# # Re-slotting the second half of a step: dense PSUM ring order, the Q/K, V, down, context and output projections, and the sum-of-squares chain across four engines

A Trainium2 kernel in raw Bass, reviewed for correctness before it was run.

## The reference

~~~python
import numpy as np
import jax
import jax.numpy as jnp
def _softmax(x, axis=-1):
    return jax.nn.softmax(x, axis=axis)
def _gelu(x):
    return jax.nn.gelu(x, approximate=True)
def _silu(x):
    return jax.nn.silu(x)
def _sigmoid(x):
    return jax.nn.sigmoid(x)
def _layernorm(x, axis=-1, eps=1e-05):
    m = jnp.mean(x, axis=axis, keepdims=True)
    v = jnp.var(x, axis=axis, keepdims=True)
    return (x - m) / jnp.sqrt(v + eps)
def _scatter_add(tgt, idx, src, axis=0):
    return tgt.at[idx].add(src)
def _segment_sum(src, seg, n):
    return jax.ops.segment_sum(src, seg, n)
kernel_name = 'mk_early_fusion_d1_tok_img1024_r4_9fe0ab'
def setup_inputs(seed: int=0):
    np.random.seed(seed)
    _w = jnp.asarray
    def _rec_inputs():
        import jax
        import jax.numpy as jnp
        _rk = jax.random.key(seed)
        x = -0.000356955 + 1 * jax.random.normal(jax.random.fold_in(_rk, 1), (64, 3, 224, 224), jnp.float32)
        txt = -0.000394971 + 1.15376 * jax.random.normal(jax.random.fold_in(_rk, 2), (64, 32, 256), jnp.float32)
        return (x, txt)
    x, txt = _rec_inputs()
    def _L0_tok_setup():
        import jax, jax.numpy as jnp
        import numpy as np
        PATCH = 16
        H = W = 224
        C = 3
        NP_SIDE = H // PATCH
        NUM_PATCHES = NP_SIDE * NP_SIDE
        PATCH_DIM = C * PATCH * PATCH
        EMBED = 256
        key = jax.random.key(seed)
        k1, k2, k3, k4 = jax.random.split(key, 4)
        B = 128
        raw_pixels = jax.random.normal(k1, (B, C, H, W), dtype=jnp.float32)
        bound = 1.0 / np.sqrt(PATCH_DIM)
        W_embed = jax.random.uniform(k2, (PATCH_DIM, EMBED), minval=-bound, maxval=bound, dtype=jnp.float32)
        b_embed = jax.random.uniform(k3, (EMBED,), minval=-bound, maxval=bound, dtype=jnp.float32)
        pos_embed = jax.random.normal(k4, (1, NUM_PATCHES, EMBED), dtype=jnp.float32)
        return {'raw_pixels': raw_pixels, 'W_embed': W_embed, 'b_embed': b_embed, 'pos_embed': pos_embed}
    _L0_tok_all = _L0_tok_setup()
    _L0_tok_in = {k: v for k, v in _L0_tok_all.items() if k in ('W_embed', 'b_embed', 'pos_embed')}
    del _L0_tok_all
    def _L0_attn_setup():
        import jax, jax.numpy as jnp
        import numpy as np
        NUM_HEADS = 16
        key = jax.random.key(seed)
        ks = jax.random.split(key, 6)
        B, S, D = (2, 512, 256)
        x = jax.random.normal(ks[0], (B, S, D), dtype=jnp.float32)
        scale = 0.02
        Wq = jax.random.normal(ks[1], (D, D), dtype=jnp.float32) * scale
        Wk = jax.random.normal(ks[2], (D, D), dtype=jnp.float32) * scale
        Wv = jax.random.normal(ks[3], (D, D), dtype=jnp.float32) * scale
        Wo = jax.random.normal(ks[4], (D, D), dtype=jnp.float32) * scale
        bo = jax.random.normal(ks[5], (D,), dtype=jnp.float32) * scale
        return {'x': x, 'Wq': Wq, 'Wk': Wk, 'Wv': Wv, 'Wo': Wo, 'bo': bo}
    _L0_attn_all = _L0_attn_setup()
    _L0_attn_in = {k: v for k, v in _L0_attn_all.items() if k in ('Wq', 'Wk', 'Wv', 'Wo', 'bo')}
    del _L0_attn_all
    def _L0_ffn_setup():
        import jax, jax.numpy as jnp
        import numpy as np
        EPS = 1e-08
        def _ternary_linear(x, w):
            alpha = jnp.mean(jnp.abs(w))
            w_t = jnp.sign(w) * (jnp.abs(w) > 0.5 * alpha).astype(w.dtype)
            w_q = w + jax.lax.stop_gradient(w_t - w)
            d = x.shape[-1]
            rms = jnp.sqrt(jnp.sum(x * x, axis=-1, keepdims=True)) / jnp.sqrt(jnp.asarray(d, x.dtype))
            x_norm = x / (rms + EPS)
            return jnp.einsum('bsd,fd->bsf', x_norm, w_q)
        key = jax.random.key(seed)
        k1, k2, k3 = jax.random.split(key, 3)
        d_model, d_ff = (256, 1024)
        B, S = (4, 1024)
        x = jax.random.normal(k1, (B, S, d_model), dtype=jnp.float32)
        w_up = jax.random.normal(k2, (d_ff, d_model), dtype=jnp.float32) * 0.02
        w_down = jax.random.normal(k3, (d_model, d_ff), dtype=jnp.float32) * 0.02
        return {'x': x, 'w_up': w_up, 'w_down': w_down}
    _L0_ffn_all = _L0_ffn_setup()
    _L0_ffn_in = {k: v for k, v in _L0_ffn_all.items() if k in ('w_up', 'w_down')}
    del _L0_ffn_all
    return {'x': x, 'txt': txt, 'L0_tok_W_embed': _L0_tok_in['W_embed'], 'L0_tok_b_embed': _L0_tok_in['b_embed'], 'L0_tok_pos_embed': _L0_tok_in['pos_embed'], 'L0_attn_Wq': _L0_attn_in['Wq'], 'L0_attn_Wk': _L0_attn_in['Wk'], 'L0_attn_Wv': _L0_attn_in['Wv'], 'L0_attn_Wo': _L0_attn_in['Wo'], 'L0_attn_bo': _L0_attn_in['bo'], 'L0_ffn_w_up': _L0_ffn_in['w_up'], 'L0_ffn_w_down': _L0_ffn_in['w_down']}
def reference(x, txt, L0_tok_W_embed, L0_tok_b_embed, L0_tok_pos_embed, L0_attn_Wq, L0_attn_Wk, L0_attn_Wv, L0_attn_Wo, L0_attn_bo, L0_ffn_w_up, L0_ffn_w_down):
    import jax
    import jax.numpy as jnp
    def _L0_tok_ref(raw_pixels, W_embed, b_embed, pos_embed):
        import jax, jax.numpy as jnp
        import numpy as np
        PATCH = 16
        H = W = 224
        C = 3
        NP_SIDE = H // PATCH
        NUM_PATCHES = NP_SIDE * NP_SIDE
        PATCH_DIM = C * PATCH * PATCH
        EMBED = 256
        B = raw_pixels.shape[0]
        patches = raw_pixels.reshape(B, C, NP_SIDE, PATCH, NP_SIDE, PATCH)
        patches = patches.transpose(0, 2, 4, 1, 3, 5).reshape(B, NUM_PATCHES, PATCH_DIM)
        x = jnp.einsum('bnd,de->bne', patches, W_embed) + b_embed
        return x + pos_embed
    def _L0_attn_ref(x, Wq, Wk, Wv, Wo, bo):
        import jax, jax.numpy as jnp
        import numpy as np
        NUM_HEADS = 16
        B, S, D = x.shape
        H = NUM_HEADS
        hd = D // H
        q = (x @ Wq.T).reshape(B, S, H, hd).transpose(0, 2, 1, 3)
        k = (x @ Wk.T).reshape(B, S, H, hd).transpose(0, 2, 1, 3)
        v = (x @ Wv.T).reshape(B, S, H, hd).transpose(0, 2, 1, 3)
        scores = jnp.einsum('bhqd,bhkd->bhqk', q, k) / jnp.sqrt(jnp.float32(hd))
        causal = jnp.triu(jnp.ones((S, S), dtype=bool), k=1)
        scores = jnp.where(causal, -jnp.inf, scores)
        probs = jax.nn.softmax(scores, axis=-1)
        ctx = jnp.einsum('bhqk,bhkd->bhqd', probs, v)
        ctx = ctx.transpose(0, 2, 1, 3).reshape(B, S, D)
        return ctx @ Wo.T + bo
    def _L0_ffn_ref(x, w_up, w_down):
        import jax, jax.numpy as jnp
        import numpy as np
        EPS = 1e-08
        def _ternary_linear(x, w):
            alpha = jnp.mean(jnp.abs(w))
            w_t = jnp.sign(w) * (jnp.abs(w) > 0.5 * alpha).astype(w.dtype)
            w_q = w + jax.lax.stop_gradient(w_t - w)
            d = x.shape[-1]
            rms = jnp.sqrt(jnp.sum(x * x, axis=-1, keepdims=True)) / jnp.sqrt(jnp.asarray(d, x.dtype))
            x_norm = x / (rms + EPS)
            return jnp.einsum('bsd,fd->bsf', x_norm, w_q)
        h = jax.nn.gelu(_ternary_linear(x, w_up), approximate=False)
        return _ternary_linear(h, w_down)
    h = _L0_tok_ref(x, L0_tok_W_embed, L0_tok_b_embed, L0_tok_pos_embed)
    h = jnp.concatenate([h, txt], axis=1)
    h = h + _L0_attn_ref(_layernorm(h, axis=-1), L0_attn_Wq, L0_attn_Wk, L0_attn_Wv, L0_attn_Wo, L0_attn_bo)
    h = h + _L0_ffn_ref(_layernorm(h, axis=-1), L0_ffn_w_up, L0_ffn_w_down)
    return h
_drawn_inputs = setup_inputs
def setup_inputs(seed=0):
    import zlib
    import numpy as np
    out = dict(_drawn_inputs(seed))
    spreads = {}
    factors = {'L0_tok_b_embed': 3.03,
     'L0_attn_Wq': 8.0,
     'L0_attn_Wk': 8.0,
     'L0_attn_Wv': 3.205,
     'L0_attn_Wo': 2.934,
     'L0_attn_bo': 3.027}
    for name, (base, spread) in spreads.items():
        noise = np.random.default_rng([zlib.crc32(name.encode()), seed]).standard_normal(out[name].shape)
        drawn = base * np.exp(spread * noise) if base else spread * noise
        out[name] = jnp.asarray(drawn.astype(out[name].dtype))
    for name, factor in factors.items():
        out[name] = (out[name] * factor).astype(out[name].dtype)
    return out
~~~

## The kernel before

This version passed the check below.

Parts that the change does not touch are left out, as marked.

~~~python
from contextlib import ExitStack
import numpy as np
import concourse.bass as bass
from concourse import mybir
ALU = mybir.AluOpType
ACT = mybir.ActivationFunctionType
AX = mybir.AxisListType
F32 = mybir.dt.float32
F32R = mybir.dt.float32r
F16 = mybir.dt.float16
BF16 = mybir.dt.bfloat16
B, C, SIDE, PATCH = 64, 3, 224, 16
NS = SIDE // PATCH
NPATCH = NS * NS
TXT = 32
S = NPATCH + TXT
R = S // 2
RP1 = NPATCH - R
D, H, HD, FF = 256, 16, 16, 1024
NPAIR = B // 2
T2 = 2 * S
TP = 2 * NPATCH
PROWS = 2 * C * NS
PCOLS = PATCH * SIDE
NFF = FF // 128
NXG = [(0, 5), (5, 10), (10, 14)]
HS = H * S
PAD = 16
VW = 1 + 3 * HD
PARTS = [(0, 0), (0, 1), (0, 2), (1, 0), (1, 1), (2, 0)]
KS = len(PARTS) * HD
KM = KS + 3
EPS = 1e-5
RMS_EPS = 1e-8
NEG = -1e30
DENSE = ([("pix", k) for k in range(6)]
         + [("emb", 0), ("x2t", 0), ("x2t", 1), ("up", 0), ("up", 1), ("up", 2), ("emb", 1), ("ht", 0),
            ("ht", 1), ("up", 3), ("up", 4), ("up", 5), ("up", 6), ("up", 7), ("xt", 0), ("xt", 1),
            ("qk", 0), ("qk", 1), ("dn", 0), ("ss", 0), ("qk", 2), ("qk", 3), ("v", 0), ("v", 1),
            ("dn", 1), ("ct", 0), ("ct", 1), ("o", 0), ("o", 1), ("spare", 0)])
QK_AT = {13: 0, 14: 1, 16: 2, 17: 3}
DOWN_AT = {15: (0, 1), 16: (2, 3), 18: (4, 5), 19: (6, 7)}
EMB_AT = {3: (0, 0), 4: (0, 1), 6: (1, 0), 7: (1, 1)}
UP_AT = {5: (0, 1, 2), 9: (3, 4, 5), 10: (6, 7)}
GELU_AT = {5: (0, 1, 2), 9: (3, 4, 5, 6, 7)}
SQ_AT = {6: (0, 1), 7: (2,), 9: (3,), 10: (4, 5), 11: (6,), 12: (7,)}
ACC_AT = {6: (1,), 8: (2,), 10: (3,), 11: (4, 5), 12: (6,), 13: (7,)}
GLV_AT = {7: (1,), 10: (3,), 11: (5,), 12: (6,), 13: (7,)}
GLP_AT = {7: (0,), 8: (2,), 10: (4,)}
PER = {"pix": 6, "emb": 2, "ct": 2, "up": 8, "o": 2, "ht": 2, "xt": 2, "qk": 4, "v": 2, "ss": 1,
       "dn": 2, "x2t": 2}
LAG = {"pix": 0, "emb": 0, "ht": 0, "xt": 0, "qk": 0, "v": 0, "ct": 2, "o": 2, "x2t": 3, "up": 3,
       "ss": 3, "dn": 3}
NDENSE = len(DENSE)
assert NDENSE % 3 == 0
def build(nc, x, txt, w_embed, b_embed, pos, wqkvo, bo, w_upT, w_downT, out):
    qk_scr = nc.dram_tensor("qk_scr", (2, 2, 2, 3, 2, 128, S), BF16, kind="Internal").ap()
    m_scr = nc.dram_tensor("m_scr", (2, 2, 48, S), BF16, kind="Internal").ap()
    with ExitStack() as ctx:
        def sb(name, shape, dt):
            return ctx.enter_context(nc.sbuf_tensor(name, shape, dt))
        def sem(name):
            return ctx.enter_context(nc.semaphore(name))
        ident = sb("ident", [128, 128], F32)
        identb = sb("identb", [128, 128], BF16)
        cmask = sb("cmask", [128, R], BF16)
        onesb = sb("onesb", [128, 2], BF16)
        posb = sb("posb", [R, 2, D], F32)
        borow = sb("borow", [R, D], F32)
        we = [sb("we_hi", [128, 6, D], F32R), sb("we_lo", [128, 6, D], F32R)]
        wa = [sb("wa_hi", [128, 4, 2, D], F32R), sb("wa_lo", [128, 4, 2, D], F32R)]
        wup = sb("wup", [128, 2, FF], BF16)
        wdn = sb("wdn", [128, NFF, D], BF16)
        tern = sb("tern", [128, 8], F32)
        pix = sb("pix", [PROWS, PCOLS], F32)
# ... lines 76 to 94 left out
        PW = 3 * T2 + PAD
# ... lines 96 to 120 left out
        dense = ctx.enter_context(nc.psum_tensor("dense", [128, 3, 512], F32))
        score = ctx.enter_context(nc.psum_tensor("score", [128, 4, 512], F32))
        pvps = ctx.enter_context(nc.psum_tensor("pvps", [128, 512], F32))
# ... lines 124 to 129 left out
        s_apart = sem("s_apart")
        pe = {n: sem("pe_" + n) for n in ["pix", "emb", "ht", "xt", "qk", "v", "s", "st", "pv", "mt",
                                          "ct", "o", "x2t", "up", "ss", "dn", "init"]}
        a = {n: sem("a_" + n) for n in ["ro", "pix", "emb", "xt", "qk0", "qk1", "v0", "v1", "exp", "mt",
                                        "ct", "x2t", "gelu", "sq", "w", "xn", "xn2"]}
        v = {n: sem("v_" + n) for n in ["pix", "h", "st1", "mv1", "nb", "ve1", "ve2", "rm2", "sc2", "rms", "cx", "xt", "qkr", "vr", "v2",
                                        "max", "m0", "mr", "m1", "m2", "pl", "cu", "ct", "h2", "st2",
                                        "mv2", "nb2", "x2t", "gl", "accl", "ss", "fin", "w"]}
        p = {n: sem("p_" + n) for n in ["mask", "pl", "gl", "qk2", "bo", "rstd1", "pw2", "acc", "ss", "w"]}
        def began(pair):
            return not isinstance(pair, int) or pair >= 0
        def count(per, pair, k):
            return (min(pair, NPAIR - 1) if isinstance(pair, int) else pair) * per + k
        def apart(eng):
            eng.sem_inc(s_apart, 1)
        released = {"pix": v["pix"], "emb": a["emb"], "ht": v["h"], "xt": v["xt"], "qk": v["qkr"],
                    "v": v["vr"], "ct": v["ct"], "o": v["h2"], "x2t": v["x2t"], "up": a["gelu"],
                    "ss": v["ss"], "dn": v["fin"]}
        def live(pair):
            return not isinstance(pair, int) or 0 <= pair < NPAIR
# ... lines 150 to 194 left out
        def _(sp):
# ... lines 196 to 229 left out
            def store_parts(pair, par, k):
                if live(pair):
                    sp.wait_ge(p["qk2"], count(4, pair, k + 1))
                    sp.dma_start(qk_scr[par, k % 2, k // 2].rearrange("c b f s -> f c b s"),
                                 qkp[:, k % 2].rearrange("p c (b s) -> p c b s", b=2)
                                 ).then_inc(s_qks[par][k % 2], 16)
            def store_result(pair, hs, blk):
                if live(pair):
                    sp.wait_ge(v["fin"], count(2, pair, blk + 1))
                    sp.dma_start(out[bass.ds(pair * 2, 2), blk * R:blk * R + R].rearrange("b r d -> r b d"),
                                 h[0:R, hs, 2 * D * blk:2 * D * blk + 2 * D].rearrange(
                                     "p (b d) -> p b d", b=2)).then_inc(s_out, 16)
            def step(t, hs):
                u = hs % 2
                if live(t) and (not isinstance(t, int) or t + 1 < NPAIR):
                    sp.wait_ge(a["ro"], count(2, t, 2))
# ... lines 246 to 248 left out
                if live(t):
# ... lines 250 to 252 left out
                    if began(t - 4):
                        sp.wait_ge(s_out, count(32, t - 4, 32))
                    sp.dma_start(h[RP1:R, hs, 2 * D:4 * D].rearrange("p (b d) -> p b d", b=2),
                                 txt[bass.ds(t * 2, 2)].rearrange("b r d -> r b d")).then_inc(s_txt, 16)
                load_stacks(t - 1, 1 - u, 1, 0)
# ... lines 258 to 260 left out
                store_parts(t, u, 1)
                store_result(t - 3, (hs + 1) % 4, 0)
                store_parts(t, u, 2)
                store_parts(t, u, 3)
                load_stacks(t, u, 0, 0)
                store_result(t - 3, (hs + 1) % 4, 1)
            steps(step, sp)
            sp.wait_ge(s_out, 32 * NPAIR)
        @block.tensor
        def _(eng):
# ... lines 271 to 313 left out
            def to_columns(pair, name, m, src):
# ... lines 315 to 321 left out
                last.then_inc(pe[name], 1)
            def queries_keys(pair, k):
                eng.wait_ge(*emptied(pair, "qk", k))
                ps = bank_of("qk", k)
                if k == 0:
                    eng.wait_ge(v["xt"], count(2, pair, 2))
                for c in range(2):
                    last = three(ps[:, 0:T2], [w[:, k % 2, c, (k // 2) * 128:(k // 2) * 128 + 128] for w in wa],
                                 [q[:, c] for q in aT], c == 0, c == 1)
                last.then_inc(pe["qk"], 1)
            def token_product(pair, name, blk, wi):
                eng.wait_ge(*emptied(pair, name, blk))
                ps = bank_of(name, blk)
# ... lines 335 to 340 left out
            def up(pair, m):
# ... lines 342 to 349 left out
                last.then_inc(pe["up"], 1)
            def sum_squares(pair):
                eng.wait_ge(*emptied(pair, "ss", 0))
                ps = bank_of("ss", 0)
                eng.wait_ge(v["accl"], count(1, pair, 1))
                for j in range(4):
                    c0 = col(j // 2, j % 2)
                    mm(ps[0:R, j:j + 1], hi_view(acc[:, c0:c0 + R]), onesb[:, 0:1], start=True, stop=False)
                    last = mm(ps[0:R, j:j + 1], accl[:, c0:c0 + R], onesb[:, 0:1], start=False, stop=True)
                last.then_inc(pe["ss"], 1)
            def down(pair, blk, part):
                if part == 0:
                    eng.wait_ge(*emptied(pair, "dn", blk))
                    if blk == 0:
                        eng.wait_ge(v["gl"], count(5, pair, 5))
                        eng.wait_ge(p["gl"], count(3, pair, 3))
                b = part // 2
                c0 = col(blk, b)
                ps = bank_of("dn", blk)[0:R, b * D:b * D + D]
                for m in range(4 * (part % 2), 4 * (part % 2) + 4):
                    mm(ps, hi_view(g[:, m, c0:c0 + R]), wdn[:, m], start=(m == 0), stop=False)
                    last = mm(ps, gl[:, m, c0:c0 + R], wdn[:, m], start=False, stop=(m == NFF - 1))
                if part == 3:
                    last.then_inc(pe["dn"], 1)
            def heads_of(n):
                g4, k = divmod(n, 3)
# ... lines 376 to 410 left out
            def weighted_values(pair, par, gi):
# ... lines 412 to 424 left out
                P_, L_ = pr[gi % 2], pl[gi % 2]
# ... lines 426 to 447 left out
            def step(t, hs):
                u = hs % 2
                A, Bm, Cc, Dd = live(t), live(t - 1), live(t - 2), live(t - 3)
                for n in range(24):
                    if Bm and n == 13:
                        maxima_rows(t - 1, 0)
                    scores_columns(t, n)
                    if Bm:
                        scores_rows(t, n)
                    if A and n < 3:
                        pixels(t, 2 * n)
                        pixels(t, 2 * n + 1)
                    if Cc and n == 0:
                        maxima_rows(t - 2, 1)
                    if A and n in EMB_AT:
                        embed(t, *EMB_AT[n])
                    if Dd and n == 4:
                        eng.wait_ge(a["xn2"], count(4, t - 3, 4))
                        to_columns(t - 3, "x2t", 0, xn)
                        to_columns(t - 3, "x2t", 1, xn)
                    if A and n == 8:
                        hidden_rows(t, 0)
                        hidden_rows(t, 1)
                    if Dd:
                        for m in UP_AT.get(n, ()):
                            up(t - 3, m)
                    if A and n == 12:
                        eng.wait_ge(a["xn"], count(4, t, 4))
                        to_columns(t, "xt", 0, xn)
                        to_columns(t, "xt", 1, xn)
                    if A and n in QK_AT and n < 15:
                        queries_keys(t, QK_AT[n])
                    if Dd and n in (15, 16):
                        for part in DOWN_AT[n]:
                            down(t - 3, part // 4, part % 4)
                    if Dd and n == 15:
                        sum_squares(t - 3)
                    if A and n in (16, 17):
                        queries_keys(t, n - 14)
                    if A and n in (17, 18):
                        token_product(t, "v", n - 17, 2)
                    if Dd and n in (18, 19):
                        for part in DOWN_AT[n]:
                            down(t - 3, part // 4, part % 4)
                    if n % 3 == 1:
                        pair, gi = (t - 2, n // 3 + 2) if n < 18 else (t - 1, n // 3 - 6)
                        if live(pair):
                            weighted_values(pair, u if n < 18 else 1 - u, gi)
                    if Cc and n == 19:
                        eng.wait_ge(v["cx"], count(8, t - 2, 8))
                        to_columns(t - 2, "ct", 0, cx[:].rearrange("p j d -> p (j d)"))
                        to_columns(t - 2, "ct", 1, cx[:].rearrange("p j d -> p (j d)"))
                    if Cc and n == 20:
                        eng.wait_ge(v["ct"], count(2, t - 2, 2))
                    if Cc and n in (20, 21):
                        token_product(t - 2, "o", n - 20, 3)
            steps(step, eng)
        @block.scalar
        def _(eng):
            act = nc.scalar.activation
            gf = g[:].rearrange("p a b -> p (a b)")
            eng.wait_ge(s_w, 16 * 7)
            act(we[0][:].rearrange("p a b -> p (a b)"), gf[:, 0:1536], ACT.Copy).then_inc(a["w"], 1)
            act(wa[0][:].rearrange("p a b c -> p (a b c)"), gf[:, 1536:3584], ACT.Copy).then_inc(a["w"], 1)
            def reorder(pair, ph):
                if ph == 0:
                    eng.wait_ge(s_pix, count(16, pair, 16))
                    if began(pair - 4):
                        eng.wait_ge(pe["dn"], count(2, pair - 4, 2))
                    if isinstance(pair, int) and pair == 0:
                        eng.wait_ge(v["w"], 11)
                    if began(pair - 1):
                        eng.wait_ge(pe["pix"], count(6, pair - 1, 6))
                half = PCOLS // 2
                act(patches[:, ph].rearrange("p n (q w) -> p q n w", q=8),
                    pix[:, ph * half:ph * half + half].rearrange("p (q n w) -> p q n w", q=8, n=NS),
                    ACT.Copy).then_inc(a["ro"], 1)
            def pixels_hi(pair, k):
                n0, n1 = NXG[k % 3]
                eng.wait_ge(pe["pix"], count(6, pair, k + 1))
                if k == 0:
                    if began(pair - 1):
# ... lines 530 to 549 left out
            def gelu(pair, m):
                eng.wait_ge(pe["up"], count(8, pair, m + 1))
                if m == 0:
                    if began(pair - 1):
                        eng.wait_ge(pe["dn"], count(2, pair - 1, 2))
                    eng.wait_ge(pe["pix"], count(6, pair, 6))
                act(g[:, m], bank_of("up", m)[:, 0:T2], ACT.Gelu).then_inc(a["gelu"], 1)
# ... lines 557 to 564 left out
            def part_qk(pair, u, k, i):
                if i == 1:
                    eng.wait_ge(v["qkr"], count(4, pair, k + 1))
                    act(qkp[:, k % 2, 1], qkr[:], ACT.Copy).then_inc(a["qk1"], 1)
                    return
                eng.wait_ge(pe["qk"], count(4, pair, k + 1))
                if k >= 2:
                    eng.wait_ge(s_qks[u][k % 2], stores(pair, u, 1))
                elif began(pair - 1):
                    eng.wait_ge(s_qks[1 - u][k % 2], stores(pair - 1, 1 - u, 2))
                act(qkp[:, k % 2, 0], bank_of("qk", k)[:, 0:T2], ACT.Copy).then_inc(a["qk0"], 1)
            def value_part(pair, u, blk, i):
                dst = vp[:, u, 2 * blk:2 * blk + 2].rearrange("p b e c -> p (b e) c")[:, :, 1 + HD * i:1 + HD * i + HD]
# ... lines 578 to 592 left out
            def maxima(pair, b):
# ... lines 594 to 596 left out
                act(mT[:, b], pvps[0:48, 0:256].bitcast(BF16)[:, 0:S], ACT.Copy).then_inc(a["mt"], 1)
            reorder(0, 0)
            reorder(0, 1)
            def step(t, hs):
                u = hs % 2
                A, Bm, Cc, Dd = live(t), live(t - 1), live(t - 2), live(t - 3)
                following = A and (not isinstance(t, int) or t + 1 < NPAIR)
                for n in range(24):
                    if Bm and n == 13:
                        maxima(t - 1, 0)
                    if A and n == 11:
                        if began(t - 1):
                            eng.wait_ge(pe["xt"], count(2, t - 1, 2))
                        if began(t - 3):
                            eng.wait_ge(pe["x2t"], count(2, t - 3, 2))
                        normalized(h[0:R, hs], xn, rstd1[:], nb1, a["xn"], v["nb"], t)
                    if Dd and n == 3:
                        eng.wait_ge(pe["xt"], count(2, t - 1, 2))
                        if began(t - 4):
                            eng.wait_ge(pe["x2t"], count(2, t - 4, 2))
                        normalized(h[0:R, (hs + 1) % 4], xn, sc2[:], nb2, a["xn2"], v["nb2"], t - 3)
                    exponential(t, n)
                    if A and n - 1 in QK_AT:
                        part_qk(t, u, QK_AT[n - 1], 1)
                    if A and n < 3:
                        pixels_hi(t, 2 * n)
                        pixels_hi(t, 2 * n + 1)
                    if Cc and n == 0:
                        maxima(t - 2, 1)
                    if A and n in (5, 8):
# ... lines 627 to 630 left out
                        act(hT[:, m], bank_of("emb", m)[:, 0:TP], ACT.Copy).then_inc(a["emb"], 1)
                    if Dd and n == 4:
                        if began(t - 4):
                            eng.wait_ge(pe["up"], count(8, t - 4, 8))
                        hi_part("x2t", 0, xT2[0], t - 3)
                        hi_part("x2t", 1, xT2[0], t - 3)
                    if A and n == 12:
                        if began(t - 3):
                            eng.wait_ge(pe["o"], count(2, t - 3, 2))
                        if began(t - 1):
                            eng.wait_ge(pe["v"], count(2, t - 1, 2))
                        hi_part("xt", 0, aT[0], t)
                        hi_part("xt", 1, aT[0], t)
                    if A and n in QK_AT:
                        part_qk(t, u, QK_AT[n], 0)
                    if Dd:
                        for m in GELU_AT.get(n, ()):
                            gelu(t - 3, m)
                        for m in SQ_AT.get(n, ()):
                            square(t - 3, m)
                    if A and n == 18:
                        value_part(t, u, 0, 1)
                    if A and n in (17, 18):
                        value_part(t, u, n - 17, 0)
                    if A and n == 19:
                        value_part(t, u, 1, 1)
                    if Cc and n == 19 and A:
                        eng.wait_ge(pe["v"], count(2, t, 2))
                    if Cc and n == 19:
                        hi_part("ct", 0, aT[0], t - 2)
                        hi_part("ct", 1, aT[0], t - 2)
                    if following and n in (21, 22):
                        reorder(t + 1, n - 21)
            steps(step, eng)
        @block.vector
        def _(eng):
            tt, ts = nc.vector.tensor_tensor, nc.vector.tensor_scalar
            gf = g[:].rearrange("p a b -> p (a b)")
            hf, h2f = [h[:, i:i + 2].rearrange("p a b -> p (a b)") for i in (0, 2)]
            eng.memset(onesb[:], 1.0)
            for i, e in enumerate((-0.5, 0.5)):
                eng.memset(exps[:, i], e)
            for b in range(2):
                eng.memset(qst[b][:, HS:], 0.0)
                eng.memset(kst[b][:, HS:], 0.0)
                eng.memset(kst[b][KS:KM, 0:HS], 1.0)
                eng.memset(pr[b][:, 3 * T2:], 0.0)
                eng.memset(pl[b][:, 3 * T2:], 0.0)
            eng.memset(vp[:, :, :, :, 0:1].rearrange("p u j e c -> p (u j e) c"), 1.0)
            eng.memset(onesf, 1.0).then_inc(v["w"], 1)
            eng.wait_ge(s_w, 16 * 7)
            nc.vector.tensor_reduce(tern[:, 0:1], hf, AX.X, ALU.add, apply_absolute_value=True).then_inc(v["w"], 1)
            nc.vector.tensor_reduce(tern[:, 1:2], h2f, AX.X, ALU.add, apply_absolute_value=True).then_inc(v["w"], 1)
            eng.wait_ge(pe["init"], 1)
            ts(tern[:, 2:4], dense[:, 0, 0:2], 0.5 / (D * FF), None, ALU.mult).then_inc(v["w"], 1)
            ts(tern[:, 4:6], dense[:, 0, 0:2], -0.5 / (D * FF), None, ALU.mult).then_inc(v["w"], 1)
            eng.wait_ge(v["w"], 5)
            for i, (src, dst) in enumerate(((hf, wup[:].rearrange("p a b -> p (a b)")),
                                            (h2f, wdn[:].rearrange("p a b -> p (a b)")))):
# ... lines 690 to 739 left out
            def gelu_lo(pair, m):
                eng.wait_ge(a["gelu"], count(8, pair, m + 1))
                if m == 1:
                    if began(pair - 1):
                        eng.wait_ge(pe["dn"], count(2, pair - 1, 2))
                tt(gl[:, m], g[:, m], hi_view(g[:, m]), ALU.subtract).then_inc(v["gl"], 1)
            def residual(pair, hs, blk):
                eng.wait_ge(pe["o"], count(2, pair, blk + 1))
                if blk == 0:
                    eng.wait_ge(p["bo"], count(1, pair, 1))
                w = slice(2 * D * blk, 2 * D * blk + 2 * D)
                tt(h[0:R, hs, w], bank_of("o", blk)[0:R, 0:2 * D], h[0:R, hs, w], ALU.add).then_inc(v["h2"], 1)
            def moments(src, st, mv, s_st, s_mv, pair):
                for j in range(4):
# ... lines 754 to 769 left out
            def maxima_parts(pair, b):
                eng.wait_ge(v["max"], count(24, pair, 12 * b + 12))
                if began(pair - 1):
                    eng.wait_ge(pe["mt"], count(2, pair - 1, b + 1))
                part = [mp[:, b, :, i] for i in range(3)]
                ts(part[0], mx[:, b], -1.0, None, ALU.mult).then_inc(v["m0"], 1)
                eng.wait_ge(v["m0"], count(2, pair, b + 1))
                nc.vector.scalar_tensor_tensor(out=mr[:, b], in0=mx[:, b], scalar=-1.0, in1=part[0],
                                               op0=ALU.mult, op1=ALU.subtract).then_inc(v["mr"], 1)
                eng.wait_ge(v["mr"], count(2, pair, b + 1))
                nc.vector.tensor_copy(part[1], mr[:, b]).then_inc(v["m1"], 1)
                eng.wait_ge(v["m1"], count(2, pair, b + 1))
                tt(part[2], mr[:, b], part[1], ALU.subtract).then_inc(v["m2"], 1)
            def hidden(pair, hs, blk):
                eng.wait_ge(pe["ht"], count(2, pair, blk + 1))
                if blk == 0:
                    if began(pair - 4):
                        eng.wait_ge(s_out, count(32, pair - 4, 32))
                w = R if blk == 0 else RP1
                tt(h[0:w, hs, 2 * D * blk:2 * D * blk + 2 * D].rearrange("p (b d) -> p b d", b=2),
                   bank_of("ht", blk)[0:w].rearrange("p (b d) -> p b d", b=2),
                   posb[0:w, blk].rearrange("p (o d) -> p o d", o=1).broadcast_to([w, 2, D]),
                   ALU.add).then_inc(v["h"], 1)
            def qk_rest(pair, k):
                eng.wait_ge(a["qk0"], count(4, pair, k + 1))
                if k or began(pair - 1):
                    eng.wait_ge(p["qk2"], count(4, pair, k))
                tt(qkr[:], bank_of("qk", k)[:, 0:T2], qkp[:, k % 2, 0], ALU.subtract).then_inc(v["qkr"], 1)
            def value_rest(pair, u, blk, i):
                dst = [vp[:, u, 2 * blk:2 * blk + 2].rearrange("p b e c -> p (b e) c")[:, :, 1 + HD * k:1 + HD * k + HD]
# ... lines 800 to 837 left out
            def rms_of(pair):
                eng.wait_ge(p["ss"], count(1, pair, 1))
                ts(ssq[:, 3], ssq[:, 1], RMS_EPS, None, ALU.add).then_inc(v["rms"], 1)
                eng.wait_ge(v["rms"], count(2, pair, 1))
                nc.vector.reciprocal(ssq[:, 2], ssq[:, 3]).then_inc(v["rms"], 1)
                eng.wait_ge(v["rms"], count(2, pair, 2))
            def final(pair, hs, blk):
                eng.wait_ge(pe["dn"], count(2, pair, blk + 1))
                if blk == 0:
                    rms_of(pair)
                for b in range(2):
                    w = slice((2 * blk + b) * D, (2 * blk + b + 1) * D)
                    last = nc.vector.scalar_tensor_tensor(
                        out=h[0:R, hs, w], in0=bank_of("dn", blk)[0:R, b * D:b * D + D],
                        scalar=ssq[:, 2, 2 * blk + b:2 * blk + b + 1], in1=h[0:R, hs, w],
                        op0=ALU.mult, op1=ALU.add)
                last.then_inc(v["fin"], 1)
            def step(t, hs):
                u = hs % 2
                A, Bm, Cc, Dd = live(t), live(t - 1), live(t - 2), live(t - 3)
                for n in range(24):
                    if Bm:
# ... lines 860 to 862 left out
                    if A and n < 3:
                        pixels_lo(t, 2 * n)
                        pixels_lo(t, 2 * n + 1)
                    if Dd and n == 0:
                        eng.wait_ge(v["h2"], count(2, t - 3, 2))
                        if began(t - 4):
                            eng.wait_ge(v["nb2"], count(1, t - 4, 1))
                        moments(h[0:R, (hs + 1) % 4], st2, mv2, v["st2"], v["mv2"], t - 3)
                        eng.wait_ge(v["mv2"], count(4, t - 3, 4))
                        if began(t - 4):
                            eng.wait_ge(p["pw2"], count(1, t - 4, 1))
                        var = mv2[:, :, 1:2].rearrange("p j o -> p (j o)")
                        ts(ve2[:, 0], var, EPS, None, ALU.add)
                        nc.vector.tensor_copy(ve2[:, 1], var).then_inc(v["ve2"], 1)
                    if Dd and n == 2:
                        scale_of(t - 3)
                    if Dd and n == 4:
                        lo_part("x2t", 0, xT2[0], xT2[1], t - 3)
                        lo_part("x2t", 1, xT2[0], xT2[1], t - 3)
                    if A and n == 8:
                        hidden(t, hs, 0)
                        hidden(t, hs, 1)
                    if A and n == 8:
                        eng.wait_ge(v["h"], count(2, t, 2))
                        eng.wait_ge(s_txt, count(16, t, 16))
                        if began(t - 1):
                            eng.wait_ge(v["nb"], count(1, t - 1, 1))
                        moments(h[0:R, hs], st1, mv1, v["st1"], v["mv1"], t)
                        eng.wait_ge(v["mv1"], count(4, t, 4))
                        if began(t - 1):
                            eng.wait_ge(p["rstd1"], count(1, t - 1, 1))
                        ts(ve1[:], mv1[:, :, 1:2].rearrange("p j o -> p (j o)"), EPS, None,
                           ALU.add).then_inc(v["ve1"], 1)
                    if Dd and n == 14:
                        eng.wait_ge(p["acc"], count(7, t - 3, 7))
                        if began(t - 4):
                            eng.wait_ge(pe["ss"], count(1, t - 4, 1))
                        tt(accl[:], acc[:], hi_view(acc[:]), ALU.subtract).then_inc(v["accl"], 1)
                    if A and n == 9:
                        eng.wait_ge(p["rstd1"], count(1, t, 1))
                        if began(t - 1):
                            eng.wait_ge(a["xn"], count(4, t - 1, 4))
                        bias_of(mv1, rstd1[:], nb1, v["nb"])
                    if Dd and n == 15:
                        eng.wait_ge(pe["ss"], count(1, t - 3, 1))
                        if began(t - 4):
                            eng.wait_ge(p["ss"], count(1, t - 4, 1))
                        ts(ssq[:, 0], bank_of("ss", 0)[0:R, 0:4], 1.0 / FF, None, ALU.mult).then_inc(v["ss"], 1)
                    if A and n == 12:
                        lo_part("xt", 0, aT[0][:].bitcast(F32), aT[1], t)
                        lo_part("xt", 1, aT[0][:].bitcast(F32), aT[1], t)
                    if A and n in QK_AT:
                        qk_rest(t, QK_AT[n])
                    if Dd:
                        for m in GLV_AT.get(n, ()):
                            gelu_lo(t - 3, m)
                    if A and n == 18:
                        value_rest(t, u, 0, 1)
                    if A and n in (17, 18):
                        value_rest(t, u, n - 17, 0)
                    if A and n == 19:
                        value_rest(t, u, 1, 1)
                    if Dd and n in (16, 20):
                        final(t - 3, (hs + 1) % 4, (n - 16) // 4)
                    if Cc and n == 19:
                        lo_part("ct", 0, aT[0][:].bitcast(F32), aT[1], t - 2)
                        lo_part("ct", 1, aT[0][:].bitcast(F32), aT[1], t - 2)
                    if Cc and n in (21, 22):
                        residual(t - 2, (hs + 2) % 4, n - 21)
                    if n % 3 == 2:
                        old, gi = (t - 2, n // 3 + 2) if n < 18 else (t - 1, n // 3 - 6)
                        new, gn = (t - 2, n // 3 + 3) if n < 15 else (t - 1, n // 3 - 5)
                        if live(old):
                            collect(old, gi)
                        if live(new):
                            remainders(new, gn)
                        if live(old):
                            normalize(old, gi)
            steps(step, eng)
        @block.gpsimd
        def _(eng):
            tt, ts = nc.gpsimd.tensor_tensor, nc.gpsimd.tensor_scalar
            for idn in (ident, identb):
                eng.memset(idn[:], 0.0).then_inc(p["w"], 1)
            eng.memset(cmask[:], 0.0).then_inc(p["w"], 1)
            eng.wait_ge(p["w"], 3)
            for idn in (ident, identb):
                nc.gpsimd.affine_select(out=idn[:], in_=idn[:], compare_op=ALU.not_equal, fill=1.0, base=0,
                                        pattern=[[-1, 128]], channel_multiplier=1).then_inc(p["w"], 1)
            nc.gpsimd.affine_select(out=cmask[:], in_=cmask[:], compare_op=ALU.is_ge, fill=NEG, base=0,
                                    pattern=[[-1, R]], channel_multiplier=1).then_inc(p["w"], 1)
            eng.wait_ge(v["w"], 1)
            def causal(pair, gi, k):
                Pb = pr[gi % 2]
                blocks = Pb[:, (0, 2 * T2)[k]:(2 * T2, 3 * T2)[k]].rearrange("p (e w) -> p e w", e=4)[:, :, 0:R]
# ... lines 958 to 966 left out
                elif began(pair - 1):
                    eng.wait_ge(pe["pv"], count(8, pair - 1, 7 + gi))
                w = slice(2 * T2, 3 * T2)
                tt(pl[gi % 2][:, w], Pb[:, w], hi_view(Pb[:, w]), ALU.subtract).then_inc(p["pl"], 1)
            def gelu_lo(pair, m):
                eng.wait_ge(a["gelu"], count(8, pair, m + 1))
                if m == 0:
                    if began(pair - 1):
                        eng.wait_ge(pe["dn"], count(2, pair - 1, 2))
                tt(gl[:, m], g[:, m], hi_view(g[:, m]), ALU.subtract).then_inc(p["gl"], 1)
            def qk_last(pair, k):
                eng.wait_ge(a["qk1"], count(4, pair, k + 1))
                tt(qkp[:, k % 2, 2], qkr[:], qkp[:, k % 2, 1], ALU.subtract).then_inc(p["qk2"], 1)
            def accumulate(pair, m):
                eng.wait_ge(a["sq"], count(8, pair, m + 1))
                if m == 1:
                    if began(pair - 1):
                        eng.wait_ge(pe["ss"], count(1, pair - 1, 1))
                    if began(pair - 1):
                        eng.wait_ge(v["accl"], count(1, pair - 1, 1))
                else:
                    eng.wait_ge(p["acc"], count(7, pair, m - 1))
                tt(acc[:], sq[:, 0] if m == 1 else acc[:], sq[:, m % 2], ALU.add).then_inc(p["acc"], 1)
            def step(t, hs):
                A, Bm, Cc, Dd = live(t), live(t - 1), live(t - 2), live(t - 3)
                for n in range(24):
                    if n % 3:
                        pair, gi = (t - 2, n // 3 + 3) if n < 15 else (t - 1, n // 3 - 5)
                        if live(pair):
                            causal(pair, gi, n % 3 - 1)
                    if Dd and n == 1:
                        eng.wait_ge(v["ve2"], count(1, t - 3, 1))
                        if began(t - 4):
                            eng.wait_ge(v["sc2"], count(1, t - 4, 1))
                        tt(pw2[:], ve2[:], exps[:], ALU.pow).then_inc(p["pw2"], 1)
                    if A and n == 8:
                        eng.wait_ge(v["ve1"], count(1, t, 1))
                        if began(t - 1):
                            eng.wait_ge(a["xn"], count(4, t - 1, 4))
                        tt(rstd1[:], ve1[:], exps[:, 0], ALU.pow).then_inc(p["rstd1"], 1)
                    if A and n - 1 in QK_AT:
                        qk_last(t, QK_AT[n - 1])
                    if Dd:
                        for m in ACC_AT.get(n, ()):
                            accumulate(t - 3, m)
                        for m in GLP_AT.get(n, ()):
                            gelu_lo(t - 3, m)
                    if Dd and n == 15:
                        eng.wait_ge(v["ss"], count(1, t - 3, 1))
                        if began(t - 4):
                            eng.wait_ge(v["rms"], count(2, t - 4, 2))
                        tt(ssq[:, 1], ssq[:, 0], exps[:, 1], ALU.pow).then_inc(p["ss"], 1)
                    if A and n == 20:
                        eng.wait_ge(a["xn"], count(4, t, 4))
                        hb = h[0:R, hs].rearrange("p (j d) -> p j d", j=4)
                        tt(hb, hb, borow[:].rearrange("p (o d) -> p o d", o=1).broadcast_to([R, 4, D]),
                           ALU.add).then_inc(p["bo"], 1)
            steps(step, eng)
def kernel(x, txt, L0_tok_W_embed, L0_tok_b_embed, L0_tok_pos_embed, L0_attn_Wq, L0_attn_Wk,
           L0_attn_Wv, L0_attn_Wo, L0_attn_bo, L0_ffn_w_up, L0_ffn_w_down):
    import concourse.bacc as bacc
    from concourse.bass_utils import run_bass_kernel_spmd
    def contiguous(z):
        return np.ascontiguousarray(z)
    we = np.asarray(L0_tok_W_embed).reshape(6, 128, D).transpose(1, 0, 2).reshape(128, 6 * D)
    def interleaved(w):
        return w.reshape(D, 2, 8, HD).transpose(0, 1, 3, 2).reshape(D, D)
    wq, wk, wv, wo = (np.asarray(z).T for z in (L0_attn_Wq, L0_attn_Wk, L0_attn_Wv, L0_attn_Wo))
    wqkvo = np.stack([interleaved(wq), interleaved(wk), wv, wo]).reshape(4, 2, 128, D)
    wqkvo = wqkvo.transpose(2, 0, 1, 3).reshape(128, 8 * D)
    w_upT = np.asarray(L0_ffn_w_up).T.reshape(2, 128, FF).transpose(1, 0, 2).reshape(128, 2 * FF)
    w_downT = np.asarray(L0_ffn_w_down).T.reshape(NFF, 128, D).transpose(1, 0, 2).reshape(128, NFF * D)
    pos = np.asarray(L0_tok_pos_embed)[0]
    pos = np.concatenate([pos, pos[:TXT]]).reshape(2, R, D).transpose(1, 0, 2)
# ... lines 1041 to 1048 left out
    args = [nc.dram_tensor(n, z.shape, mybir.dt.from_np(z.dtype), kind="ExternalInput").ap()
            for n, z in arrays.items()]
    out = nc.dram_tensor("out", (B, S, D), F32, kind="ExternalOutput").ap()
# ... lines 1052 to 1055 left out
~~~

## The change

The change spreads the late slots of each 24-slot step more evenly. The V products alternate with the last two Q/K products, and the second down product, the context transpose, the output projection and the next pair's pixel reorder each move one slot later. The squares, after the first two at slot 6, and their accumulation run one per slot, with GpSimd accumulating at the start of its slot, so the sum of squares is taken at slot 16 and `final` runs at slots 17 and 21. The `DENSE` order is rewritten to follow the new TensorE order, so the three dense PSUM banks keep rotating behind the same release semaphores.

~~~diff
--- before.py
+++ after.py
@@ -35,19 +35,19 @@
 NEG = -1e30
 DENSE = ([("pix", k) for k in range(6)]
          + [("emb", 0), ("x2t", 0), ("x2t", 1), ("up", 0), ("up", 1), ("up", 2), ("emb", 1), ("ht", 0),
             ("ht", 1), ("up", 3), ("up", 4), ("up", 5), ("up", 6), ("up", 7), ("xt", 0), ("xt", 1),
-            ("qk", 0), ("qk", 1), ("dn", 0), ("ss", 0), ("qk", 2), ("qk", 3), ("v", 0), ("v", 1),
+            ("qk", 0), ("qk", 1), ("dn", 0), ("ss", 0), ("v", 0), ("qk", 2), ("v", 1), ("qk", 3),
             ("dn", 1), ("ct", 0), ("ct", 1), ("o", 0), ("o", 1), ("spare", 0)])
-QK_AT = {13: 0, 14: 1, 16: 2, 17: 3}
-DOWN_AT = {15: (0, 1), 16: (2, 3), 18: (4, 5), 19: (6, 7)}
+QK_AT = {13: 0, 14: 1, 17: 2, 18: 3}
+DOWN_AT = {15: (0, 1), 16: (2, 3), 19: (4, 5), 20: (6, 7)}
 EMB_AT = {3: (0, 0), 4: (0, 1), 6: (1, 0), 7: (1, 1)}
 UP_AT = {5: (0, 1, 2), 9: (3, 4, 5), 10: (6, 7)}
 GELU_AT = {5: (0, 1, 2), 9: (3, 4, 5, 6, 7)}
-SQ_AT = {6: (0, 1), 7: (2,), 9: (3,), 10: (4, 5), 11: (6,), 12: (7,)}
-ACC_AT = {6: (1,), 8: (2,), 10: (3,), 11: (4, 5), 12: (6,), 13: (7,)}
+SQ_AT = {6: (0, 1), 7: (2,), 9: (3,), 10: (4,), 11: (5,), 12: (6,), 13: (7,)}
+ACC_AT = {7: (1,), 8: (2,), 10: (3,), 11: (4,), 12: (5,), 13: (6,), 14: (7,)}
 GLV_AT = {7: (1,), 10: (3,), 11: (5,), 12: (6,), 13: (7,)}
-GLP_AT = {7: (0,), 8: (2,), 10: (4,)}
+GLP_AT = {7: (0,), 8: (2,), 11: (4,)}
 PER = {"pix": 6, "emb": 2, "ct": 2, "up": 8, "o": 2, "ht": 2, "xt": 2, "qk": 4, "v": 2, "ss": 1,
        "dn": 2, "x2t": 2}
 LAG = {"pix": 0, "emb": 0, "ht": 0, "xt": 0, "qk": 0, "v": 0, "ct": 2, "o": 2, "x2t": 3, "up": 3,
        "ss": 3, "dn": 3}
@@ -476,32 +476,31 @@
                         to_columns(t, "xt", 0, xn)
                         to_columns(t, "xt", 1, xn)
                     if A and n in QK_AT and n < 15:
                         queries_keys(t, QK_AT[n])
-                    if Dd and n in (15, 16):
+                    if Dd and n == 16:
+                        sum_squares(t - 3)
+                    if Dd and n in (15, 16, 19):
                         for part in DOWN_AT[n]:
                             down(t - 3, part // 4, part % 4)
-                    if Dd and n == 15:
-                        sum_squares(t - 3)
-                    if A and n in (16, 17):
-                        queries_keys(t, n - 14)
                     if A and n in (17, 18):
                         token_product(t, "v", n - 17, 2)
-                    if Dd and n in (18, 19):
-                        for part in DOWN_AT[n]:
-                            down(t - 3, part // 4, part % 4)
+                        queries_keys(t, n - 15)
                     if n % 3 == 1:
                         pair, gi = (t - 2, n // 3 + 2) if n < 18 else (t - 1, n // 3 - 6)
                         if live(pair):
                             weighted_values(pair, u if n < 18 else 1 - u, gi)
-                    if Cc and n == 19:
+                    if Cc and n == 20:
                         eng.wait_ge(v["cx"], count(8, t - 2, 8))
                         to_columns(t - 2, "ct", 0, cx[:].rearrange("p j d -> p (j d)"))
                         to_columns(t - 2, "ct", 1, cx[:].rearrange("p j d -> p (j d)"))
-                    if Cc and n == 20:
+                    if Dd and n == 20:
+                        for part in DOWN_AT[n]:
+                            down(t - 3, part // 4, part % 4)
+                    if Cc and n == 21:
                         eng.wait_ge(v["ct"], count(2, t - 2, 2))
-                    if Cc and n in (20, 21):
-                        token_product(t - 2, "o", n - 20, 3)
+                    if Cc and n in (21, 22):
+                        token_product(t - 2, "o", n - 21, 3)
             steps(step, eng)
         @block.scalar
         def _(eng):
             act = nc.scalar.activation
@@ -653,15 +652,15 @@
                     if A and n in (17, 18):
                         value_part(t, u, n - 17, 0)
                     if A and n == 19:
                         value_part(t, u, 1, 1)
-                    if Cc and n == 19 and A:
+                    if Cc and n == 20 and A:
                         eng.wait_ge(pe["v"], count(2, t, 2))
-                    if Cc and n == 19:
+                    if Cc and n == 20:
                         hi_part("ct", 0, aT[0], t - 2)
                         hi_part("ct", 1, aT[0], t - 2)
-                    if following and n in (21, 22):
-                        reorder(t + 1, n - 21)
+                    if following and n in (22, 23):
+                        reorder(t + 1, n - 22)
             steps(step, eng)
         @block.vector
         def _(eng):
             tt, ts = nc.vector.tensor_tensor, nc.vector.tensor_scalar
@@ -892,9 +891,9 @@
                         if began(t - 1):
                             eng.wait_ge(p["rstd1"], count(1, t - 1, 1))
                         ts(ve1[:], mv1[:, :, 1:2].rearrange("p j o -> p (j o)"), EPS, None,
                            ALU.add).then_inc(v["ve1"], 1)
-                    if Dd and n == 14:
+                    if Dd and n == 15:
                         eng.wait_ge(p["acc"], count(7, t - 3, 7))
                         if began(t - 4):
                             eng.wait_ge(pe["ss"], count(1, t - 4, 1))
                         tt(accl[:], acc[:], hi_view(acc[:]), ALU.subtract).then_inc(v["accl"], 1)
@@ -902,9 +901,9 @@
                         eng.wait_ge(p["rstd1"], count(1, t, 1))
                         if began(t - 1):
                             eng.wait_ge(a["xn"], count(4, t - 1, 4))
                         bias_of(mv1, rstd1[:], nb1, v["nb"])
-                    if Dd and n == 15:
+                    if Dd and n == 16:
                         eng.wait_ge(pe["ss"], count(1, t - 3, 1))
                         if began(t - 4):
                             eng.wait_ge(p["ss"], count(1, t - 4, 1))
                         ts(ssq[:, 0], bank_of("ss", 0)[0:R, 0:4], 1.0 / FF, None, ALU.mult).then_inc(v["ss"], 1)
@@ -915,21 +914,21 @@
                         qk_rest(t, QK_AT[n])
                     if Dd:
                         for m in GLV_AT.get(n, ()):
                             gelu_lo(t - 3, m)
+                    if Dd and n in (17, 21):
+                        final(t - 3, (hs + 1) % 4, (n - 17) // 4)
                     if A and n == 18:
                         value_rest(t, u, 0, 1)
                     if A and n in (17, 18):
                         value_rest(t, u, n - 17, 0)
                     if A and n == 19:
                         value_rest(t, u, 1, 1)
-                    if Dd and n in (16, 20):
-                        final(t - 3, (hs + 1) % 4, (n - 16) // 4)
-                    if Cc and n == 19:
+                    if Cc and n == 20:
                         lo_part("ct", 0, aT[0][:].bitcast(F32), aT[1], t - 2)
                         lo_part("ct", 1, aT[0][:].bitcast(F32), aT[1], t - 2)
-                    if Cc and n in (21, 22):
-                        residual(t - 2, (hs + 2) % 4, n - 21)
+                    if Cc and n in (22, 23):
+                        residual(t - 2, (hs + 2) % 4, n - 22)
                     if n % 3 == 2:
                         old, gi = (t - 2, n // 3 + 2) if n < 18 else (t - 1, n // 3 - 6)
                         new, gn = (t - 2, n // 3 + 3) if n < 15 else (t - 1, n // 3 - 5)
                         if live(old):
@@ -989,8 +988,11 @@
                 tt(acc[:], sq[:, 0] if m == 1 else acc[:], sq[:, m % 2], ALU.add).then_inc(p["acc"], 1)
             def step(t, hs):
                 A, Bm, Cc, Dd = live(t), live(t - 1), live(t - 2), live(t - 3)
                 for n in range(24):
+                    if Dd:
+                        for m in ACC_AT.get(n, ()):
+                            accumulate(t - 3, m)
                     if n % 3:
                         pair, gi = (t - 2, n // 3 + 3) if n < 15 else (t - 1, n // 3 - 5)
                         if live(pair):
                             causal(pair, gi, n % 3 - 1)
@@ -1006,13 +1008,11 @@
                         tt(rstd1[:], ve1[:], exps[:, 0], ALU.pow).then_inc(p["rstd1"], 1)
                     if A and n - 1 in QK_AT:
                         qk_last(t, QK_AT[n - 1])
                     if Dd:
-                        for m in ACC_AT.get(n, ()):
-                            accumulate(t - 3, m)
                         for m in GLP_AT.get(n, ()):
                             gelu_lo(t - 3, m)
-                    if Dd and n == 15:
+                    if Dd and n == 16:
                         eng.wait_ge(v["ss"], count(1, t - 3, 1))
                         if began(t - 4):
                             eng.wait_ge(v["rms"], count(2, t - 4, 2))
                         tt(ssq[:, 1], ssq[:, 0], exps[:, 1], ALU.pow).then_inc(p["ss"], 1)
~~~

## The check

The check is the build for the chip, then a run in the instruction-level simulator with its race detector on. The run must end, and the outputs must be finite and agree with the reference within bounds. The ways it can end:

A. it passes
B. a data race: two accesses to the same memory (SBUF, PSUM or DRAM) that nothing orders, a PSUM bank conflict among them
C. a semaphore race: a wait that different increments can meet, or an increment or clear that is not ordered with a wait and can change what the wait sees
D. deadlock or hang: instructions wait on each other for ever, whether the build finds the cycle, the simulator stops, or the run times out
E. NaN or inf turns up in an output or on the way
F. wrong values: finite, but they differ from the reference by more than the check allows
G. a read of memory that was never written or still holds another tile's data, or an access out of bounds
H. the build refuses the kernel: no space, an operand or instruction that the hardware rules do not allow, or a check of the builder such as low-precision accumulation
I. the chip stops the program with an error

## The review, before the run

The greatest risk is the dense ring. `DENSE` has 36 entries over three banks. `bank_of` and `emptied` are not shown. The tensor `[128, 3, 512]`, `assert NDENSE % 3 == 0`, `LAG` and `released` all point to bank = index mod 3, with each entry waiting for the release of the entry three places earlier. The old schedule is consistent with that reading.

**New ring positions.** dn0 is 24 (bank 0), ss0 25 (bank 1), v0 26 (bank 2), qk2 27 (bank 0), v1 28 (bank 1), qk3 29 (bank 2), dn1 30 (bank 0).
- v0 waits for qk1 (`v["qkr"]`, DVE slot 14).
- qk2 waits for dn0, so `v["fin"] >= 2(t-3)+1`.
- v1 waits for ss0 (DVE slot 16).
- qk3 waits for v0 (`v["vr"]`, expected from DVE slot 17).
- dn1 waits for qk2.

TensorE issues these in ring order: dn0 starts at 15, ss and the rest of dn0 at 16, v0 and qk2 at 17, v1 and qk3 at 18, dn1 at 19–20.

**qk2 against `final`, the place to trust least.** Before the change, qk2 sat at 26 behind qk1. It was qk3, at slot 17, that needed dn0 released, and `final` for block 0 had already run at DVE slot 16. Now qk2 needs that release at slot 17, and `final` has also moved to slot 17. DVE's order within slot 17 is:
1. `if A and n in QK_AT: qk_rest(t, QK_AT[n])`, which is `qk_rest(t, 2)`.
2. `if Dd and n in (17, 21): final(...)`.

Take t = 3, the first step with both A and Dd live.
- DVE stops in `qk_rest(3, 2)` on `a["qk0"] >= 4*3+3 = 15`.
- That increment is ScalarE's `part_qk(3, u, 2, 0)`, which waits for `pe["qk"] >= 15`.
- That increment is `queries_keys(3, 2)`, whose `emptied` waits for `v["fin"] >= 1`.
- The first `v["fin"]` increment is in `final(0, ..., 0)`, which DVE reaches only after `qk_rest(3, 2)`.

The three engines form a closed cycle. No other instruction increments `v["fin"]`, and its value is 0. Moving `final` ahead of `value_rest` does not help, because `qk_rest` still precedes it. Steps 0 to 2 have no Dd, so dn0 is not an occupant and they run.

**Other places checked.**
- Slot 18: qk3 needs v0 released. If `value_rest(0, 0)` makes the `vr` increment, as its position suggests, it comes at DVE slot 17, before `qk_rest(t, 3)`. No cycle.
- Slot 21: o0 needs `fin` 2. `final` block 1 waits only for dn1, finished by TensorE at 20. `residual` is at 22. No cycle.
- aT reuse: qk3 now reads aT after v1, while ScalarE still waits only for `pe["v"]` before `hi_part("ct")`. ScalarE has already waited for all four `pe["qk"]` in `part_qk(..., 3, 0)` at slot 18, so the overwrite is ordered. The same wait covers the `xt` rewrite in the next step.
- Squares: acc m starts a slot after square m, and each `a["sq"]` wait is for an earlier ScalarE slot. Even if `square(m)` waits for acc m-1, square 4 at slot 10 is served by acc 3 at the start of GpSimd slot 10. There are still seven increments per pair.
- Sum of squares: acc 7 at GpSimd 14, `accl` at DVE 15, ss at TensorE 16, `ssq` at DVE 16, pow at GpSimd 16, `rms_of` at DVE 17. The order is sound.
- `reorder(t+1)` at 22/23 waits for `pe["dn"]`, completed at TensorE slot 20.
- dn accumulation: column half b=0 finishes before b=1 issues its `start`. By the Trainium skill's PSUM page, that start clears written-bits over the bank and leaves the data. The ct transposes between dn1's halves use banks 1 and 2.
- Shapes, dtypes and arithmetic are unchanged.

The remaining doubt is the hidden `emptied`. A rule that did not tie qk2 to dn0 would leave two users of one bank unordered.

Chances: A 4%, B 3%, C 1%, D 89%, E 0.5%, F 1%, G 0.5%, H 0.5%, I 0.5%.

Forecast: D

## The result

The version deadlocked.

~~~text
DeadlockException: Deadlock detected!
simulate(): machine quiescent with 22 timeline(s) still parked — deadlock:
  core 0 I-11543: parked on SemWait { wait: SyncWait { sync_type: semaphore, id: 121, ant_name: Some("pe_qk"), wait_mode: sem_ge_imm, wait_value: Some(15), wait_reg: None }, receive_overhead_ns: 4 }
  core 0 I-14535: parked on SemWait { wait: SyncWait { sync_type: semaphore, id: 138, ant_name: Some("a_qk0"), wait_mode: sem_ge_imm, wait_value: Some(15), wait_reg: None }, receive_overhead_ns: 11 }
  core 0 I-18027: parked on SemWait { wait: SyncWait { sync_type: semaphore, id: 139, ant_name: Some("a_qk1"), wait_mode: sem_ge_imm, wait_value: Some(15), wait_reg: None }, receive_overhead_ns: 35 }
  core 0 I-18029: parked on DeviceAcquire { device: Engine { engine: Pool, component: WAIT_STAGE }, role: OTHER, parts: DeviceParts { mask: 65535, mode: 0 } }
  core 0 I-3173: parked on DeviceAcquire { device: Engine { engine: PE, component: WAIT_STAGE }, role: OTHER, parts: DeviceParts { mask: 65535, mode: 0 } }
  core 0 I-3173: parked on SemWait { wait: SyncWait { sync_type: semaphore, id: 182, ant_name: Some("v_fin"), wait_mode: sem_ge_imm, wait_value: Some(1), wait_reg: None }, receive_overhead_ns: 29 }
  core 0 I-3174: parked on DeviceAcquire { device: Engine { engine: PE, component: WAIT_STAGE }, role: OTHER, parts: DeviceParts { mask: 65535, mode: 0 } }
  core 0 I-3175: parked on DeviceAcquire { device: Engine { engine: PE, component: WAIT_STAGE }, role: OTHER, parts: DeviceParts { mask: 65535, mode: 0 } }
  core 0 I-3176: parked on DeviceAcquire { device: Engine { engine: PE, component: WAIT_STAGE }, role: OTHER, parts: DeviceParts { mask: 65535, mode: 0 } }
  core 0 I-3177: parked on DeviceAcquire { device: Engine { engine: PE, component: WAIT_STAGE }, role: OTHER, parts: DeviceParts { mask: 65535, mode: 0 } }
  core 0 I-3178: parked on DeviceAcquire { device: Engine { engine: PE, component: WAIT_STAGE }, role: OTHER, parts: DeviceParts { mask: 65535, mode: 0 } }
  core 0 I-3180: parked on DeviceAcquire { device: Engine { engine: PE, component: WAIT_STAGE }, role: OTHER, parts: DeviceParts { mask: 65535, mode: 0 } }
  core 0 I-3181: parked on DeviceAcquire { device: Engine { engine: PE, component: WAIT_STAGE }, role: OTHER, parts: DeviceParts { mask: 65535, mode: 0 } }
  core 0 I-337: parked on SemWait { wait: SyncWait { sync_type: semaphore, id: 182, ant_name: Some("v_fin"), wait_mode: sem_ge_imm, wait_value: Some(1), wait_reg: None }, receive_overhead_ns: 0 }
  Core 0: ACT waits for PE, PE waits for DVE, DVE waits for ACT.
[cut]
~~~

## The repair

A later version passed the same check. Against the failing version:

~~~diff
--- before.py
+++ after.py
@@ -904,25 +904,25 @@
                         bias_of(mv1, rstd1[:], nb1, v["nb"])
                     if Dd and n == 16:
                         eng.wait_ge(pe["ss"], count(1, t - 3, 1))
                         if began(t - 4):
                             eng.wait_ge(p["ss"], count(1, t - 4, 1))
                         ts(ssq[:, 0], bank_of("ss", 0)[0:R, 0:4], 1.0 / FF, None, ALU.mult).then_inc(v["ss"], 1)
                     if A and n == 12:
                         lo_part("xt", 0, aT[0][:].bitcast(F32), aT[1], t)
                         lo_part("xt", 1, aT[0][:].bitcast(F32), aT[1], t)
+                    if Dd and n in (17, 21):
+                        final(t - 3, (hs + 1) % 4, (n - 17) // 4)
                     if A and n in QK_AT:
                         qk_rest(t, QK_AT[n])
                     if Dd:
                         for m in GLV_AT.get(n, ()):
                             gelu_lo(t - 3, m)
-                    if Dd and n in (17, 21):
-                        final(t - 3, (hs + 1) % 4, (n - 17) // 4)
                     if A and n == 18:
                         value_rest(t, u, 0, 1)
                     if A and n in (17, 18):
                         value_rest(t, u, n - 17, 0)
                     if A and n == 19:
                         value_rest(t, u, 1, 1)
                     if Cc and n == 20:
                         lo_part("ct", 0, aT[0][:].bitcast(F32), aT[1], t - 2)
                         lo_part("ct", 1, aT[0][:].bitcast(F32), aT[1], t - 2)
~~~

## Which parts matter

Each of these was run through the same check:

- only the part of the repair at lines 913 to 913 (from `if A and n in QK_AT:`) of the failing version: failed with a data race ("RaceCondition: Single-core race (core 0) / READ(ssq) without proper synchronization with prior op WRITE(ssq) which is DVE instruction #313, but this READ is only synchronized with DVE instructions through #311. / Prior Instruction I-14547 : DVE TensorScalarPtr wait:S[p_ss]>=1 out=[dt.float32@ssq_set+12:[[16, 114], [1, 4]]] in=[dt.float32@ssq_set+4:[[16, 114], [1, 4]], 0.00000001] op0=AluOpType.add reverse0=False op1=AluOpType.bypass reverse1=False apply_transpose=False is_tensor_scalar_addr=False is_scalar_tensor_tensor=False is_tensor_tensor_scan=False ")
- only the part of the repair at lines 918 to 919 (from `if Dd and n in (17, 21):`) of the failing version: deadlocked, as before

## Why

The new ring order and the new place of `final` close a cycle over three engines. It first closes in step t = 3, where A (pair 3) and Dd (pair 0) are both live.

**The ring.** `bank_of` and `emptied` are left out. `assert NDENSE % 3 == 0` and three dense banks point to each entry waiting for the release of the entry three places earlier. In the new `DENSE`, `("dn", 0)` is entry 24 and `("qk", 2)` is entry 27. So qk2 needs `v["fin"]`, the release of dn.

**Code order on each engine, slot 17.**
- TensorE has finished `down` for block 0 in slot 16. In slot 17 it issues the V product for block 0, then `queries_keys(3, 2)`.
- ScalarE runs `part_qk(3, u, 2, 0)`, which waits for `pe["qk"]` at 4·3+3 = 15.
- DVE runs `qk_rest(t, QK_AT[n])`, here `qk_rest(3, 2)`, which waits for `a["qk0"]` at 15. After it stands `if Dd and n in (17, 21):` with `final(0, ..., 0)`, the first call in the printed code to increment `v["fin"]`.

TensorE needs `v["fin"]` at 1, and the holder is `final`, later on DVE. DVE stands before `final` on `a["qk0"]`, and the holder is ScalarE. ScalarE stands on `pe["qk"]`, and the holder is TensorE's qk2. The tool prints `pe_qk` 15, `a_qk0` 15 and `v_fin` 1, and sums up: "ACT waits for PE, PE waits for DVE, DVE waits for ACT."

Two parked waits are victims. `a_qk1` at 15 fits GpSimd's `qk_last(3, 2)`, behind ScalarE. The second `v_fin` wait at 1 fits SP's `store_result`. The entries on a WAIT_STAGE fit work queued behind the parked waits; one of them carries the id of the PE's own `v_fin` wait, I-3173.

**Why the old version ran.** Its qk2 was entry 26, behind qk1. The entry behind dn0 was qk3, used in slot 17, and `final` ran in slot 16. `qk_rest` for k = 2 also preceded `final` in slot 16, but it did not depend on the release of dn0.

**The repair.** It moves `final` above `qk_rest` in the DVE step. For block 0, `final` needs `pe["dn"]` (TensorE slot 16) and `p["ss"]` (GpSimd slot 16), neither of which depends on qk2. `fin` can then rise, qk2 can issue, and `qk_rest` is served. This is a cure: the order of work changes, and no wait is weakened.

**The runs of parts.**
- Deleting the old call alone deadlocked as before. No `final` is left to raise `v["fin"]`.
- Inserting the early call alone gave a data race on `ssq`. The old call is still there, so `final` runs twice for the pair. In the second `rms_of` the wait for `v["rms"]` at 1 is already met by the first call. The reciprocal is then no longer ordered behind the new write to `ssq[:, 3]`, the write that the tool prints.

The tool's numbers fit that reading. The READ is ordered through #311 and the write is #313; the one instruction between `final`'s last operation and the second `rms_of` is the subtract of `qk_rest`. If so, `qk_rest` had already run, and the early call had broken the cycle. On that reading the insertion breaks this cycle, and the deletion is needed to keep `final` single.

At slot 21 the move changes nothing, since none of the guarded calls it passes runs there. The re-slotted squares, accumulation, `ct`, `o` and `reorder` remain in the version that passed.

The evidence does not show the text of `emptied`. That qk2 is what waits on `v_fin` on the PE rests on the inferred ring and on the printed values. The tool's list is cut.

## On a chip

It would hang on a chip too: each engine has its own instruction stream and waits on semaphores, and the printed code contains no other increment of `v["fin"]` that could free TensorE. The Trainium skill's page on debugging hangs names an unsatisfiable set of semaphore waits as a cause of kernel hangs, which end as an execute timeout. No chip run is shown.

## The review in hindsight

The review was right, in letter and in cause. The deciding step was to write out DVE's order inside slot 17 and not stop at slot numbers: "Moving `final` ahead of `value_rest` does not help, because `qk_rest` still precedes it." Before that it had recounted the ring and found that the entry behind dn0 was now qk2, where it had been qk3.

Its numbers, 15 for `pe["qk"]` and `a["qk0"]` and 1 for `v["fin"]`, are those in the tool's message, and its three engines are those of the last line printed before the cut. It said openly that the rule in `emptied` was inferred, and the printed `v_fin` wait on the PE supports that inference. The places it cleared, such as the `aT` reuse, the sum-of-squares chain and `reorder`, remain in the version that passed. The runs show no real flaw.

## What to carry to other kernels

When entries of a bank ring are reordered, list for each entry the new predecessor in its bank and the instruction that releases it. Then check on the releasing engine that nothing in front of that release waits, through any other engine, for the entry itself; two operations of one engine in the same slot are still issued in the order of their lines of code. When moving a call that increments counted semaphores, insert and delete together: a second copy can meet waits that the first has already satisfied, as the data race in the partial run shows.
